# A change to a kernel

A Trainium2 kernel in raw Bass. Each change is traced through the code before it is run; then its result is given, and at the end why.

## The inputs

From the reference program:

~~~python
kernel_name = 'mk_adj_resnorm_d1_adj_r2_1de125'
_drawn_inputs = setup_inputs
def setup_inputs(seed: int=0):
    np.random.seed(seed)
    _w = jnp.asarray
    def _rec_inputs():
        import jax
        import jax.numpy as jnp
        _gk = jax.random.key(seed)
        x = -0.0005207 + 1.001 * jax.random.normal(jax.random.fold_in(_gk, 1), (2048, 256), jnp.float32)
        _a = jax.random.bernoulli(jax.random.fold_in(_gk, 2), 0.0078125, (2048, 2048))
        adj = _a.astype(jnp.int32)
        return (x, adj)
    x, adj = _rec_inputs()
    def _L0_gnn_setup():
        import jax, jax.numpy as jnp
        import numpy as np
        N = 2048
        STATE_DIM = 256
        OUTPUT_DIM = 256
        N_STEPS = 5
        W_STD = 0.02
        def _lin_params(key, out_dim, in_dim):
            W = jax.random.normal(key, (out_dim, in_dim), dtype=jnp.float32) * W_STD
            b = jnp.zeros((out_dim,), dtype=jnp.float32)
            return (W, b)
        key = jax.random.key(seed)
        ks = jax.random.split(key, 10)
        prop_state = jax.random.normal(ks[0], (N, STATE_DIM), dtype=jnp.float32)
        A = jax.random.randint(ks[1], (N, N), 0, 2, dtype=jnp.int64)
        in_W, in_b = _lin_params(ks[2], STATE_DIM, STATE_DIM)
        out_W, out_b = _lin_params(ks[3], STATE_DIM, STATE_DIM)
        r_W, r_b = _lin_params(ks[4], STATE_DIM, 3 * STATE_DIM)
        z_W, z_b = _lin_params(ks[5], STATE_DIM, 3 * STATE_DIM)
        h_W, h_b = _lin_params(ks[6], STATE_DIM, 3 * STATE_DIM)
        o1_W, o1_b = _lin_params(ks[7], STATE_DIM, STATE_DIM)
        o2_W, o2_b = _lin_params(ks[8], OUTPUT_DIM, STATE_DIM)
        return {'prop_state': prop_state, 'A': A, 'in_W': in_W, 'in_b': in_b, 'out_W': out_W, 'out_b': out_b, 'r_W': r_W, 'r_b': r_b, 'z_W': z_W, 'z_b': z_b, 'h_W': h_W, 'h_b': h_b, 'o1_W': o1_W, 'o1_b': o1_b, 'o2_W': o2_W, 'o2_b': o2_b}
    _L0_gnn_all = _L0_gnn_setup()
    _L0_gnn_in = {k: v for k, v in _L0_gnn_all.items() if k in ('in_W', 'in_b', 'out_W', 'out_b', 'r_W', 'r_b', 'z_W', 'z_b', 'h_W', 'h_b', 'o1_W', 'o1_b', 'o2_W', 'o2_b')}
    del _L0_gnn_all
    return {'x': x, 'adj': adj, 'L0_gnn_in_W': _L0_gnn_in['in_W'], 'L0_gnn_in_b': _L0_gnn_in['in_b'], 'L0_gnn_out_W': _L0_gnn_in['out_W'], 'L0_gnn_out_b': _L0_gnn_in['out_b'], 'L0_gnn_r_W': _L0_gnn_in['r_W'], 'L0_gnn_r_b': _L0_gnn_in['r_b'], 'L0_gnn_z_W': _L0_gnn_in['z_W'], 'L0_gnn_z_b': _L0_gnn_in['z_b'], 'L0_gnn_h_W': _L0_gnn_in['h_W'], 'L0_gnn_h_b': _L0_gnn_in['h_b'], 'L0_gnn_o1_W': _L0_gnn_in['o1_W'], 'L0_gnn_o1_b': _L0_gnn_in['o1_b'], 'L0_gnn_o2_W': _L0_gnn_in['o2_W'], 'L0_gnn_o2_b': _L0_gnn_in['o2_b']}
def setup_inputs(seed=0):
    import zlib
    import numpy as np
    out = dict(_drawn_inputs(seed))
    spreads = {'L0_gnn_in_b': (0.0, 0.1),
     'L0_gnn_out_b': (0.0, 0.1),
     'L0_gnn_r_b': (0.0, 0.8),
     'L0_gnn_z_b': (0.0, 0.8),
     'L0_gnn_h_b': (0.0, 0.797),
     'L0_gnn_o1_b': (0.0, 0.1),
     'L0_gnn_o2_b': (0.0, 0.1)}
    factors = {'L0_gnn_r_W': 8.0}
    for name, (base, spread) in spreads.items():
        noise = np.random.default_rng([zlib.crc32(name.encode()), seed]).standard_normal(out[name].shape)
        drawn = base * np.exp(spread * noise) if base else spread * noise
        out[name] = jnp.asarray(drawn.astype(out[name].dtype))
    for name, factor in factors.items():
        out[name] = (out[name] * factor).astype(out[name].dtype)
    return out
~~~

## The kernel

This version passes the check below.

~~~python
import concourse.bass as bass
from concourse import mybir
from contextlib import ExitStack
F32 = mybir.dt.float32
F16 = mybir.dt.float16
F8 = mybir.dt.float8e4
I32 = mybir.dt.int32
U32 = mybir.dt.uint32
ACT = mybir.ActivationFunctionType
ALU = mybir.AluOpType
AX = mybir.AxisListType.X
RMAX = bass.bass_isa.ReduceOp.max
RADD = bass.bass_isa.ReduceOp.add
P = 128
N = 2048
D = 256
STEPS = 5
FT = D // P
JT = N // P
CW = 512
CH = N // CW
JC = CW // P
KT = 3 * FT
GD = 3 * D
GT = GD // P
STG = 3
JH = JT - JC
JQ = JT - 2
TOP = 2.0 ** 14
PSC = 1.0 / N
EXP_BITS = 0x7F800000
LN_EPS = 1e-5
NEWTON = 3
PASSES = ((0, 0), (0, 1), (1, 0))
def gnn_program(nc, x, x_t, adj, adj_t, io_w, gate_w, o_w, bias, o2_b, out):
    ctx = ExitStack()
    with ctx:
        def sb(name, shape, dt):
            return ctx.enter_context(nc.sbuf_tensor(name, shape, dt))
        def sem(name):
            return ctx.enter_context(nc.semaphore(name))
        a8 = sb("a8", [P, JT, N], F8)
        at_words = sb("at_words", [P, JT * N // 4], F32)
        at8 = at_words[:, :].bitcast(F8).rearrange("p (j n) -> p j n", j=JT)
        x_nat = at_words[:, JT * N // 8:].rearrange("p (j f) -> p j f", f=D)
        x_words = at_words[:, JT * N // 8:]
        v_part = x_words[:, 0:2 * GD].rearrange("p (d m) -> p d m", d=2)
        v_sum = x_words[:, 2 * GD:4 * GD].rearrange("p (d m) -> p d m", d=2)
        state_n = sb("state_n", [P, JT, 2, D], F16)
        state_t = sb("state_t", [P, FT, N], F32)
        split_t = sb("split_t", [P, 2, FT, N], F16)
        w16 = sb("w16", [P, KT, 2, GD], F16)
        o16 = sb("o16", [P, FT, 2, 2 * D], F16)
        pq_words = sb("pq_words", [P, CH * 2 * FT * CW], F32)
        pq = pq_words[:, :].bitcast(F16).rearrange("p (c q s n) -> p c q s n", c=CH, q=2 * FT, s=2)
        slot_words = 2 * FT * CW
        gw = pq_words[:, 0:KT * GD].rearrange("p (k m) -> p k m", k=KT)
        fold = pq_words[:, KT * GD:KT * GD + 2 * FT * GD].rearrange("p (k m) -> p k m", k=2 * FT)
        next_n = pq_words[:, slot_words:slot_words + JH * D].bitcast(F16) \
            .rearrange("p (j s f) -> p j s f", j=JH, s=2)
        y = pq_words[:, 3 * slot_words:4 * slot_words].rearrange("p (b j f) -> p b j f", b=2, j=JC)
        hid = pq_words[:, slot_words:slot_words + FT * CW].rearrange("p (k n) -> p k n", k=FT)
        hid16 = pq_words[:, slot_words + FT * CW:slot_words + 2 * FT * CW].bitcast(F16) \
            .rearrange("p (k s n) -> p k s n", k=FT, s=2)
        deg_words = sb("deg_words", [P, 2 * N // 2], F32)
        deg = deg_words[:, :].bitcast(F16).rearrange("p (d n) -> p d n", d=2)
        iow = deg_words[:, 0:2 * FT * D].rearrange("p (k m) -> p k m", k=2 * FT)
        ow = deg_words[:, 2 * FT * D:].rearrange("p (k m) -> p k m", k=FT)
        diag_words = sb("diag_words", [P, 2 * JT * P // 2], F32)
        diag = diag_words[:, :].bitcast(F16).rearrange("p (d j m) -> p d j m", d=2, j=JT)
        b2_all = diag_words[:, 0:D]
        tmp = sb("tmp", [P, STG * N], F32)
        stage = tmp[:, :].bitcast(I32).rearrange("p (s n) -> p s n", s=STG)
        pre = tmp[:, 0:3 * CW].rearrange("p (b n) -> p b n", b=3)
        r_buf = tmp[:, 3 * CW:5 * CW].rearrange("p (f n) -> p f n", f=FT)
        z_buf = tmp[:, 5 * CW:7 * CW].rearrange("p (f n) -> p f n", f=FT)
        h_buf = tmp[:, 7 * CW:9 * CW].rearrange("p (f n) -> p f n", f=FT)
        rs16 = tmp[:, 9 * CW:11 * CW].bitcast(F16).rearrange("p (s f n) -> p s f n", s=2, f=FT)
        ident = sb("ident", [P, P], F16)
        ones = sb("ones", [P, P], F16)
        bias_sb = sb("bias_sb", [P, 12], F32)
        degc = sb("degc", [P, 2, JT], F32)
        vdeg = sb("vdeg", [P, 2, GT], F32)
        mx = sb("mx", [P, 12], F32)
        mall = sb("mall", [P, 6], F32)
        scal = sb("scal", [P, 12], F32)
        ln_st = sb("ln_st", [P, JC, 6], F32)
        ln_mv = sb("ln_mv", [P, JC, 2], F32)
        ln_t = sb("ln_t", [P, 4, JC], F32)
        PX, SIG, PW, OMG, OMGP, UG, UO1, UO2, OM1, OM2, T0, T1 = [scal[:, i:i + 1] for i in range(12)]
        bank = [ctx.enter_context(nc.psum_tensor(f"bank{i}", [P, CW], F32)) for i in range(8)]
        gate_bank = bank[4:7]
        tr_bank = bank[7]
        tr16 = tr_bank[:, :].bitcast(F16).rearrange("p (j s f) -> p j s f", j=JC, s=2)
        s_gws, s_ow, s_bias, s_b2 = [sem(n) for n in ("s_gws", "s_ow", "s_bias", "s_b2")]
        s_gwp = [sem(f"s_gwp{k}") for k in range(2 * FT)]
        s_xt = [sem("s_xt0"), sem("s_xt1")]
        s_x = [sem(f"s_x{c}") for c in range(CH)]
        s_adj = [sem(f"s_adj{i}") for i in range(STG)]
        s_cast = sem("s_cast")
        s_const0, s_const = sem("s_const0"), sem("s_const")
        s_mx, s_mall = sem("s_mx"), sem("s_mall")
        s_sc = sem("s_sc")
        s_snh, s_snl = sem("s_snh"), sem("s_snl")
        s_vpart, s_vsum, s_vdeg = sem("s_vpart"), sem("s_vsum"), sem("s_vdeg")
        s_fold, s_fev = sem("s_fold"), sem("s_fev")
        s_wh, s_wl = sem("s_wh"), sem("s_wl")
        s_q0, s_q0h, s_q0l = sem("s_q0"), sem("s_q0h"), sem("s_q0l")
        s_p0, s_p0h, s_p0l = sem("s_p0"), sem("s_p0h"), sem("s_p0l")
        s_diag, s_dg, s_deg = sem("s_diag"), sem("s_dg"), sem("s_deg")
        s_pq, s_pqh, s_pql = sem("s_pq"), sem("s_pqh"), sem("s_pql")
        s_gate = sem("s_gate")
        s_c0, s_c1 = sem("s_c0"), sem("s_c1")
        s_pre = sem("s_pre")
        s_act = sem("s_act")
        s_rs, s_rsh, s_rsl = sem("s_rs"), sem("s_rsh"), sem("s_rsl")
        s_keep, s_zh, s_new = sem("s_keep"), sem("s_zh"), sem("s_new")
        s_sh, s_sl = sem("s_sh"), sem("s_sl")
        s_tr, s_nat = sem("s_tr"), sem("s_nat")
        s_cur = sem("s_cur")
        s_o1, s_hid, s_hh, s_hl = sem("s_o1"), sem("s_hid"), sem("s_hh"), sem("s_hl")
        s_o2, s_y, s_ln, s_norm = sem("s_o2"), sem("s_y"), sem("s_ln"), sem("s_norm")
        s_xr = [sem("s_xr0"), sem("s_xr1")]
        s_xb = sem("s_xb")
        s_out = [sem("s_out0"), sem("s_out1")]
        def cols(c):
            return slice(c * CW, (c + 1) * CW)
        def feat(f):
            return slice(f * P, (f + 1) * P)
        def head_rows(c, j):
            return bank[j][:, 0:D] if c == CH - 1 else bank[6 + j // 2][:, (j % 2) * D:(j % 2 + 1) * D]
        def p0_bank(c, f):
            return (2 * FT + 2 * c + f) % 8
        def store_rows(sp, c):
            for h in range(2):
                sp.wait_ge(s_norm, JC * c + 2 * h + 2)
                sp.dma_start(out.rearrange("(j p) f -> p j f", p=P)[:, c * JC + 2 * h:c * JC + 2 * h + 2, :],
                             y[:, c % 2, 2 * h:2 * h + 2, :]).then_inc(s_out[c % 2], 16)
        block = ctx.enter_context(nc.Block())
        @block.sync
        def _(sp):
            io_v = io_w.rearrange("(k p) m -> p k m", p=P)
            gw_v = gate_w.rearrange("(k p) m -> p k m", p=P)
            x_v = x.rearrange("(j p) f -> p j f", p=P)
            for d in range(2):
                for k in range(FT * d, FT * (d + 1)):
                    sp.dma_start(iow[:, k, :], io_v[:, k, :]).then_inc(s_gwp[k], 16)
                    sp.dma_start(gw[:, k, :], gw_v[:, k, :]).then_inc(s_gwp[k], 16)
            sp.dma_start(bias_sb[:, :], bias).then_inc(s_bias, 16)
            for c in range(CH):
                sp.dma_start(x_nat[:, c * JC:(c + 1) * JC, :], x_v[:, c * JC:(c + 1) * JC, :]) \
                    .then_inc(s_x[c], 16)
            def load_rows(k):
                src = adj if k < JT else adj_t
                if k >= STG:
                    sp.wait_ge(s_cast, k - STG + 1)
                sp.dma_start(stage[:, k % STG, :], src[(k % JT) * P:(k % JT + 1) * P, :]) \
                    .then_inc(s_adj[k % STG], 16)
            for k in range(2 * JT):
                load_rows(k)
                if k in (3, 5):
                    i = 2 * FT + (k - 3) // 2
                    sp.dma_start(gw[:, i, :], gw_v[:, i, :]).then_inc(s_gws, 16)
                if k == JT + 1:
                    sp.dma_start(ow, o_w.rearrange("(k p) m -> p k m", p=P)).then_inc(s_ow, 16)
                if k in (11, 15, 19, 23):
                    f, half = (k - 11) // 8, (k - 11) // 4 % 2
                    ns = slice(half * N // 2, (half + 1) * N // 2)
                    sp.dma_start(state_t[:, f, ns], x_t[f * P:(f + 1) * P, ns]).then_inc(s_xt[f], 16)
            sp.wait_ge(s_dg, 8)
            sp.dma_start(b2_all, o2_b.partition_broadcast(P)).then_inc(s_b2, 16)
            sp.wait_ge(s_gate, GT * CH)
            for c in range(CH):
                if c >= 2:
                    sp.wait_ge(s_out[c % 2], 32)
                sp.dma_start(y[:, c % 2, :, :], x_v[:, c * JC:(c + 1) * JC, :]).then_inc(s_xr[c % 2], 16)
                if c >= 1:
                    store_rows(sp, c - 1)
            store_rows(sp, CH - 1)
            sp.wait_ge(s_out[0], 16 * CH)
            sp.wait_ge(s_out[1], 16 * CH)
        @block.gpsimd
        def _(pool):
            nc.gpsimd.memset(ident[:, :], 0.0).then_inc(s_const0, 1)
            nc.gpsimd.memset(ones[:, :], 1.0).then_inc(s_const, 1)
            pool.wait_ge(s_const0, 1)
            nc.gpsimd.affine_select(out=ident[:, :], in_=ident[:, :], compare_op=ALU.not_equal, fill=1.0, base=0,
                                    pattern=[[-1, P]], channel_multiplier=1).then_inc(s_const, 1)
            pool.wait_ge(s_mx, 1)
            nc.gpsimd.partition_all_reduce(mall[:, 0:1], mx[:, 0:1], P, RMAX).then_inc(s_mall, 1)
            pool.wait_ge(s_mx, 2)
            nc.gpsimd.partition_all_reduce(mall[:, 1:3], mx[:, 1:3], P, RMAX).then_inc(s_mall, 1)
            pool.wait_ge(s_vpart, 4)
            nc.gpsimd.partition_all_reduce(v_sum[:, :, :], v_part[:, :, :], P, RADD).then_inc(s_vsum, 1)
            pool.wait_ge(s_mx, 3)
            nc.gpsimd.partition_all_reduce(mall[:, 3:5], mx[:, 3:5], P, RMAX).then_inc(s_mall, 1)
            pool.wait_ge(s_b2, 16)
            for c in range(CH):
                pool.wait_ge(s_xr[c % 2], 16 * (c // 2 + 1))
                for j in range(JC):
                    last = nc.gpsimd.tensor_tensor(y[:, c % 2, j, :], y[:, c % 2, j, :], b2_all, ALU.add)
                last.then_inc(s_xb, 1)
        @block.scalar
        def _(act):
            def fold_out(d):
                act.wait_ge(s_fold, d + 1)
                for k in range(FT):
                    nc.scalar.copy(fold[:, FT * d + k, 0:CW], bank[FT * d + k][:, :])
                    last = nc.scalar.copy(fold[:, FT * d + k, CW:GD], bank[4 + d][:, k * D:(k + 1) * D])
                last.then_inc(s_fev, 1)
            def cast_rows(k):
                act.wait_ge(s_adj[k % STG], 16 * (k // STG + 1))
                if k == JT + JT // 2:
                    act.wait_ge(s_vdeg, 1)
                dst = a8 if k < JT else at8
                nc.scalar.activation(dst[:, k % JT, :], stage[:, k % STG, :], ACT.Copy,
                                     accum_out=degc[:, k // JT, k % JT:k % JT + 1], saturate=False) \
                    .then_inc(s_cast, 1)
            fold_out(0)
            cast_rows(0)
            fold_out(1)
            for k in range(1, JT):
                cast_rows(k)
            act.wait_ge(s_wl, 2)
            cast_rows(JT)
            for c in range(CH):
                for f in range(FT):
                    act.wait_ge(s_q0, 2 * c + f + 1)
                    nc.scalar.activation(pq[:, c, FT + f, 0, :], bank[2 * c + f][:, :], ACT.Copy, scale=PSC) \
                        .then_inc(s_q0h, 1)
            for k in range(JT + 1, 2 * JT):
                cast_rows(k)
            for c in range(CH):
                for f in range(FT):
                    act.wait_ge(s_p0, 2 * c + f + 1)
                    nc.scalar.activation(pq[:, c, f, 0, :], bank[p0_bank(c, f)][:, :], ACT.Copy, scale=PSC) \
                        .then_inc(s_p0h, 1)
            def pq_hi(n, q):
                act.wait_ge(s_pq, 4 * (n - CH) + q + 1)
                nc.scalar.activation(pq[:, 0, q, 0, :], bank[q][:, :], ACT.Copy, scale=PSC).then_inc(s_pqh, 1)
            def nat_out(n, c, f, direct):
                dst = state_n if direct or c == CH - 1 else next_n
                act.wait_ge(s_tr, 2 * n + f + 1)
                nc.scalar.copy(dst[:, c * JC:(c + 1) * JC, :, feat(f)], tr16).then_inc(s_nat, 1)
            def gate_act(n, gi):
                dst = (r_buf, z_buf, h_buf)[gi // FT]
                act.wait_ge(s_pre, GT * n + gi + 1)
                nc.scalar.activation(dst[:, gi % FT, :], pre[:, gi % 3, :], ACT.Tanh if gi >= 2 * FT else ACT.Sigmoid,
                                     bias=bias_sb[:, 4 + gi:5 + gi], scale=UG).then_inc(s_act, 1)
            def gates(n, c, between=False):
                gate_act(n, 0)
                gate_act(n, 1)
                gate_act(n, 2)
                for f in range(FT):
                    gate_act(n, 3 + f)
                    if between:
                        nat_out(n - 1, c - 1, f, True)
                gate_act(n, 5)
            def head_act(c):
                for m in range(FT):
                    act.wait_ge(s_o1, FT * c + m + 1)
                    nc.scalar.activation(hid[:, m, :], bank[4 + m][:, :], ACT.Tanh,
                                         bias=bias_sb[:, 10 + m:11 + m], scale=UO1).then_inc(s_hid, 1)
            def step(t, last, first_direct):
                for c in range(CH):
                    n = CH * t + c
                    if c == 0:
                        nat_out(n - 1, CH - 1, 0, first_direct)
                        nat_out(n - 1, CH - 1, 1, first_direct)
                    pq_hi(n, 0)
                    if c > 0 and not last:
                        nat_out(n - 1, c - 1, 0, False)
                    if c > 0 and last:
                        head_act(c - 1)
                    pq_hi(n, 1)
                    if c > 0 and not last:
                        nat_out(n - 1, c - 1, 1, False)
                    pq_hi(n, 2)
                    pq_hi(n, 3)
                    gates(n, c)
                if last:
                    head_act(CH - 1)
            act.wait_ge(s_bias, 16)
            for c in range(CH):
                gates(c, c, between=c > 0)
            with act.Fori(1, STEPS - 1) as t:
                step(t, False, True)
            step(STEPS - 1, True, True)
        @block.vector
        def _(dve):
            chain = [0]
            def link(ins):
                chain[0] += 1
                ins.then_inc(s_sc, 1)
                dve.wait_ge(s_sc, chain[0])
            for c in range(CH):
                dve.wait_ge(s_x[c], 16)
                last = nc.vector.tensor_reduce(mx[:, 8 + c:9 + c], x_nat[:, c * JC:(c + 1) * JC, :],
                                               mybir.AxisListType.XY, ALU.max, apply_absolute_value=True)
            link(last)
            nc.vector.tensor_reduce(mx[:, 0:1], mx[:, 8:12], AX, ALU.max).then_inc(s_mx, 1)
            dve.wait_ge(s_mall, 1)
            link(nc.vector.tensor_scalar(T0, mall[:, 0:1], 1.0, None, ALU.max))
            link(nc.vector.tensor_scalar(PX.bitcast(U32), T0.bitcast(U32), EXP_BITS, None, ALU.bitwise_and))
            link(nc.vector.reciprocal(T1, PX))
            link(nc.vector.tensor_scalar(SIG, T1, TOP, None, ALU.mult))
            for c in range(CH):
                nc.vector.tensor_scalar(state_n[:, c * JC:(c + 1) * JC, 0, :], x_nat[:, c * JC:(c + 1) * JC, :], SIG,
                                        None, ALU.mult).then_inc(s_snh, 1)
                dve.wait_ge(s_snh, c + 1)
                for j in range(c * JC, (c + 1) * JC):
                    nc.vector.scalar_tensor_tensor(state_n[:, j, 1, :], x_nat[:, j, :], SIG, state_n[:, j, 0, :],
                                                   ALU.mult, ALU.subtract).then_inc(s_snl, 1)
            dve.wait_ge(s_bias, 16)
            for d in range(2):
                dve.wait_ge(s_gwp[FT * d], 32)
                nc.vector.tensor_scalar(v_part[:, d, :], gw[:, FT * d, :], bias_sb[:, FT * d:FT * d + 1], None,
                                        ALU.mult).then_inc(s_vpart, 1)
                dve.wait_ge(s_vpart, 2 * d + 1)
                dve.wait_ge(s_gwp[FT * d + 1], 32)
                nc.vector.scalar_tensor_tensor(v_part[:, d, :], gw[:, FT * d + 1, :],
                                               bias_sb[:, FT * d + 1:FT * d + 2], v_part[:, d, :],
                                               ALU.mult, ALU.add).then_inc(s_vpart, 1)
            dve.wait_ge(s_fev, 2)
            nc.vector.tensor_reduce(mx[:, 1:2], fold, mybir.AxisListType.XY, ALU.max, apply_absolute_value=True)
            dve.wait_ge(s_gws, 32)
            nc.vector.tensor_reduce(mx[:, 2:3], gw[:, 2 * FT:, :], mybir.AxisListType.XY, ALU.max,
                                    apply_absolute_value=True).then_inc(s_mx, 1)
            dve.wait_ge(s_mall, 2)
            link(nc.vector.tensor_scalar(T0, mall[:, 1:2], 1.0 / PSC, 1e-30, ALU.mult, ALU.max))
            link(nc.vector.tensor_tensor(T1, T0, mall[:, 2:3], ALU.max))
            link(nc.vector.tensor_scalar(PW.bitcast(U32), T1.bitcast(U32), EXP_BITS, None, ALU.bitwise_and))
            link(nc.vector.reciprocal(T0, PW))
            link(nc.vector.tensor_scalar(OMG, T0, TOP, None, ALU.mult))
            link(nc.vector.tensor_scalar(OMGP, T0, TOP / PSC, None, ALU.mult))
            link(nc.vector.tensor_scalar(UG, PW, PX, 1.0 / (TOP * TOP), ALU.mult, ALU.mult))
            def split_raw(done, dst, src, scale):
                nc.vector.tensor_scalar(dst[0], src, scale, None, ALU.mult).then_inc(s_wh, 1)
                dve.wait_ge(s_wh, done)
                nc.vector.scalar_tensor_tensor(dst[1], src, scale, dst[0], ALU.mult, ALU.subtract).then_inc(s_wl, 1)
            split_raw(1, [w16[:, 0:2 * FT, i, :] for i in range(2)], fold, OMGP)
            split_raw(2, [w16[:, 2 * FT:, i, :] for i in range(2)], gw[:, 2 * FT:, :], OMG)
            def lo_of_psum(c, q, src, done):
                return nc.vector.scalar_tensor_tensor(pq[:, c, q, 1, :], src[:, :], PSC, pq[:, c, q, 0, :],
                                                      ALU.mult, ALU.subtract).then_inc(done, 1)
            dve.wait_ge(s_const, 2)
            def make_diag(d):
                dve.wait_ge(s_cast, JT * (d + 1))
                for j in range(JT):
                    last = nc.vector.tensor_scalar(diag[:, d, j, :], ident[:, :], degc[:, d, j:j + 1], None, ALU.mult)
                last.then_inc(s_diag, 1)
            dve.wait_ge(s_vsum, 1)
            for d in range(2):
                for m in range(GT):
                    part = v_part[:, d, feat(m)]
                    last = nc.vector.scalar_tensor_tensor(part, v_sum[:, d, feat(m)], 1.0, ident[:, :],
                                                          ALU.mult, ALU.mult, accum_out=vdeg[:, d, m:m + 1])
            last.then_inc(s_vdeg, 1)
            dve.wait_ge(s_vdeg, 1)
            link(nc.vector.tensor_scalar(vdeg[:, :, :], vdeg[:, :, :], SIG, OMG, ALU.mult, ALU.mult))
            for c in range(CH):
                for f in range(FT):
                    dve.wait_ge(s_q0h, 2 * c + f + 1)
                    lo_of_psum(c, FT + f, bank[2 * c + f], s_q0l)
            make_diag(0)
            dve.wait_ge(s_ow, 16)
            nc.vector.tensor_reduce(mx[:, 3:4], ow[:, :, 0:D], mybir.AxisListType.XY, ALU.max,
                                    apply_absolute_value=True)
            nc.vector.tensor_reduce(mx[:, 4:5], ow[:, :, D:2 * D], mybir.AxisListType.XY, ALU.max,
                                    apply_absolute_value=True).then_inc(s_mx, 1)
            dve.wait_ge(s_mall, 3)
            for src, om, un in ((mall[:, 3:4], OM1, UO1), (mall[:, 4:5], OM2, UO2)):
                link(nc.vector.tensor_scalar(T0, src, 1e-30, None, ALU.max))
                link(nc.vector.tensor_scalar(un.bitcast(U32), T0.bitcast(U32), EXP_BITS, None, ALU.bitwise_and))
                link(nc.vector.reciprocal(T1, un))
                link(nc.vector.tensor_scalar(om, T1, TOP, None, ALU.mult))
            link(nc.vector.tensor_scalar(T0, UO1, PX, 1.0 / (TOP * TOP), ALU.mult, ALU.mult))
            link(nc.vector.tensor_copy(UO1, T0))
            link(nc.vector.tensor_scalar(T1, UO2, 1.0 / (TOP * TOP), None, ALU.mult))
            link(nc.vector.tensor_copy(UO2, T1))
            for i, om in enumerate((OM1, OM2)):
                ms = slice(i * D, (i + 1) * D)
                split_raw(3 + i, [o16[:, :, h, ms] for h in range(2)], ow[:, :, ms], om)
            for f in range(FT):
                dve.wait_ge(s_xt[f], 32)
                split_raw(5 + f, [split_t[:, h, f, :] for h in range(2)], state_t[:, f, :], SIG)
            make_diag(1)
            def p0_lo(c, f):
                dve.wait_ge(s_p0h, 2 * c + f + 1)
                lo_of_psum(c, f, bank[p0_bank(c, f)], s_p0l)
            def deg_out(d):
                for c in range(CH):
                    dve.wait_ge(s_dg, CH * d + c + 1)
                    nc.vector.tensor_copy(deg[:, d, cols(c)], bank[4 + c][:, :]).then_inc(s_deg, 1)
            for c in range(CH):
                p0_lo(c, 0)
                if c >= CH - 2:
                    deg_out(c - (CH - 2))
                p0_lo(c, 1)
            dve.wait_ge(s_deg, 2 * CH)
            def degree_part(n, c, gi):
                g = GT * n + gi
                slot = pre[:, gi % 3, :]
                if not (isinstance(n, int) and n == 0 and gi < 3):
                    dve.wait_ge(s_act, g - 2)
                nc.vector.tensor_scalar(slot, deg[:, 0, cols(c)], vdeg[:, 0, gi:gi + 1], None, ALU.mult) \
                    .then_inc(s_c0, 1)
                dve.wait_ge(s_c0, g + 1)
                nc.vector.scalar_tensor_tensor(slot, deg[:, 1, cols(c)], vdeg[:, 1, gi:gi + 1], slot,
                                               ALU.mult, ALU.add).then_inc(s_c1, 1)
            def gate_pre(n, gi):
                g = GT * n + gi
                slot = pre[:, gi % 3, :]
                dve.wait_ge(s_c1, g + 1)
                dve.wait_ge(s_gate, g + 1)
                nc.vector.tensor_tensor(slot, gate_bank[gi % 3][:, :], slot, ALU.add).then_inc(s_pre, 1)
            def split(dst, src, k, hi_done, lo_done, scale):
                nc.vector.tensor_scalar(dst[0], src, scale, None, ALU.mult).then_inc(hi_done, 1)
                dve.wait_ge(hi_done, k)
                nc.vector.scalar_tensor_tensor(dst[1], src, scale, dst[0], ALU.mult, ALU.subtract) \
                    .then_inc(lo_done, 1)
            def reset_part(n, c, f):
                k = FT * n + f + 1
                dve.wait_ge(s_act, GT * n + f + 1)
                nc.vector.tensor_tensor(r_buf[:, f, :], r_buf[:, f, :], state_t[:, f, cols(c)], ALU.mult) \
                    .then_inc(s_rs, 1)
                dve.wait_ge(s_rs, k)
                split([rs16[:, i, f, :] for i in range(2)], r_buf[:, f, :], k, s_rsh, s_rsl, SIG)
            def keep_part(n, c, f):
                dve.wait_ge(s_act, GT * n + 2 + f + 1)
                nc.vector.scalar_tensor_tensor(r_buf[:, f, :], z_buf[:, f, :], 1.0, state_t[:, f, cols(c)],
                                               ALU.subtract, ALU.mult).then_inc(s_keep, 1)
            def update(n, c, f):
                k = FT * n + f + 1
                dve.wait_ge(s_act, GT * n + 4 + f + 1)
                nc.vector.tensor_tensor(z_buf[:, f, :], z_buf[:, f, :], h_buf[:, f, :], ALU.mult).then_inc(s_zh, 1)
                dve.wait_ge(s_zh, k)
                dve.wait_ge(s_keep, k)
                nc.vector.tensor_tensor(state_t[:, f, cols(c)], z_buf[:, f, :], r_buf[:, f, :], ALU.subtract) \
                    .then_inc(s_new, 1)
                dve.wait_ge(s_new, k)
                split([split_t[:, i, f, cols(c)] for i in range(2)], state_t[:, f, cols(c)], k, s_sh, s_sl, SIG)
            def gates(n, c):
                for f in range(FT):
                    degree_part(n, c, f)
                for f in range(FT):
                    gate_pre(n, f)
                for f in range(FT):
                    reset_part(n, c, f)
                for f in range(FT):
                    degree_part(n, c, FT + f)
                    gate_pre(n, FT + f)
                for f in range(FT):
                    keep_part(n, c, f)
                for f in range(FT):
                    degree_part(n, c, 2 * FT + f)
                for f in range(FT):
                    gate_pre(n, 2 * FT + f)
                    update(n, c, f)
            def head_split(c):
                for m in range(FT):
                    dve.wait_ge(s_hid, FT * c + m + 1)
                    split([hid16[:, m, i, :] for i in range(2)], hid[:, m, :], FT * c + m + 1, s_hh, s_hl, TOP)
            ln_chain = [0]
            def ln_link(ins):
                ln_chain[0] += 1
                ins.then_inc(s_ln, 1)
                dve.wait_ge(s_ln, ln_chain[0])
            def statistics(c, j):
                dve.wait_ge(s_y, JC * c + j + 1)
                return nc.vector.bn_stats(ln_st[:, j, :], y[:, c % 2, j, :])
            def residual(c):
                dve.wait_ge(s_xb, c + 1)
                for j in range(JC):
                    if c == CH - 1 or j % 2 == 0:
                        dve.wait_ge(s_o2, 2 * c + 1 + (j if c == CH - 1 else j // 2))
                    rows = y[:, c % 2, j, :]
                    nc.vector.scalar_tensor_tensor(rows, head_rows(c, j), UO2, rows, ALU.mult, ALU.add) \
                        .then_inc(s_y, 1)
                    if j > 0:
                        statistics(c, j - 1)
                ln_link(statistics(c, JC - 1))
            def layer_norm(c):
                for j in range(JC):
                    last = nc.vector.bn_aggr(ln_mv[:, j, :], ln_st[:, j, :])
                ln_link(last)
                var, a, b, r = [ln_t[:, i, :] for i in range(4)]
                ln_link(nc.vector.tensor_scalar(var, ln_mv[:, :, 1], LN_EPS, None, ALU.add))
                ln_link(nc.vector.tensor_scalar(a.bitcast(U32), var.bitcast(U32), 1, None, ALU.logical_shift_right))
                ln_link(nc.vector.tensor_scalar(r.bitcast(I32), a.bitcast(I32), -1.0, float(0x5F3759DF),
                                                ALU.mult, ALU.add))
                for _ in range(NEWTON):
                    ln_link(nc.vector.tensor_tensor(a, r, r, ALU.mult))
                    ln_link(nc.vector.scalar_tensor_tensor(b, a, -0.5, var, ALU.mult, ALU.mult))
                    ln_link(nc.vector.scalar_tensor_tensor(r, b, 1.5, r, ALU.add, ALU.mult))
                for j in range(JC):
                    nc.vector.tensor_scalar(y[:, c % 2, j, :], y[:, c % 2, j, :], ln_mv[:, j, 0:1], ln_t[:, 3, j:j + 1],
                                            ALU.subtract, ALU.mult).then_inc(s_norm, 1)
            def pq_lo(n, q):
                dve.wait_ge(s_pqh, 4 * (n - CH) + q + 1)
                lo_of_psum(0, q, bank[q], s_pql)
            def step(t, last):
                for c in range(CH):
                    n = CH * t + c
                    pq_lo(n, 0)
                    if last and c > 0:
                        head_split(c - 1)
                    pq_lo(n, 1)
                    pq_lo(n, 2)
                    if last and c > 0:
                        residual(c - 1)
                        layer_norm(c - 1)
                    pq_lo(n, 3)
                    if c == CH - 1 and not last:
                        dve.wait_ge(s_nat, 2 * n)
                        nc.vector.tensor_copy(state_n[:, 0:JH, :, :], next_n).then_inc(s_cur, 1)
                    gates(n, c)
                if last:
                    head_split(CH - 1)
                    residual(CH - 1)
                    layer_norm(CH - 1)
            for c in range(CH):
                gates(c, c)
            with dve.Fori(1, STEPS - 1) as t:
                step(t, False)
            step(STEPS - 1, True)
        @block.tensor
        def _(pe):
            for d in range(2):
                wide = [(bank[FT * d + k][:, :], k, 0, CW) for k in range(FT)]
                narrow = [(bank[4 + d][:, k * D:(k + 1) * D], k, CW, GD) for k in range(FT)]
                order = [(p, ct) for ct in range(FT) for p in wide] + [(p, ct) for p in narrow for ct in range(FT)]
                for (dst, k, lo, hi), ct in order:
                    pe.wait_ge(s_gwp[FT * d + ct], 32)
                    last = nc.tensor.matmul(dst, iow[:, FT * d + ct, feat(k)], gw[:, FT * d + ct, lo:hi],
                                            start=ct == 0, stop=ct == FT - 1)
                last.then_inc(s_fold, 1)
            def adj_mm(dst, adj8, j, part, f, c):
                return nc.tensor.matmul(dst[:, :], state_n[:, j, part, feat(f)], adj8[:, j, cols(c)],
                                        start=j == 0 and part == 0, stop=j == JT - 1 and part == 1)
            pe.wait_ge(s_fev, 1)
            for j in range(JQ):
                pe.wait_ge(s_snl, j + 1)
                pe.wait_ge(s_cast, j + 1)
                for b in (0, 1, 4, 6, 7, 2, 3, 5):
                    if j == 0 and b == 2:
                        pe.wait_ge(s_fev, 2)
                    for part in range(2):
                        adj_mm(bank[b], a8, j, part, b % 2, b // 2)
            pe.wait_ge(s_snl, JT)
            pe.wait_ge(s_cast, JT)
            for c in range(CH):
                for f in range(FT):
                    for j in range(JQ, JT):
                        for part in range(2):
                            last = adj_mm(bank[2 * c + f], a8, j, part, f, c)
                    last.then_inc(s_q0, 1)
            for j in range(JQ):
                pe.wait_ge(s_cast, JT + j + 1)
                for c in (2, 3, 0, 1):
                    for f in range(FT):
                        if j == 0:
                            pe.wait_ge(s_q0h, p0_bank(c, f) + 1)
                            pe.wait_ge(s_q0l, p0_bank(c, f) + 1)
                        for part in range(2):
                            adj_mm(bank[p0_bank(c, f)], at8, j, part, f, c)
            pe.wait_ge(s_cast, 2 * JT)
            def spread_degrees(d):
                pe.wait_ge(s_diag, d + 1)
                for c in range(CH):
                    if d == 0:
                        pe.wait_ge(s_p0h, c + 1)
                        pe.wait_ge(s_p0l, c + 1)
                    else:
                        pe.wait_ge(s_deg, c + 1)
                    nc.tensor.matmul(bank[4 + c][:, :], ones[:, :], diag[:, d, c * JC:(c + 1) * JC, :],
                                     start=True, stop=True).then_inc(s_dg, 1)
            pe.wait_ge(s_const, 2)
            for c in range(CH):
                for f in range(FT):
                    for j in range(JQ, JT):
                        for part in range(2):
                            last = adj_mm(bank[p0_bank(c, f)], at8, j, part, f, c)
                    last.then_inc(s_p0, 1)
                    if c >= CH - 2 and f == 0:
                        spread_degrees(c - (CH - 2))
            def products(n, c, q, tiles):
                for j in tiles:
                    for part in range(2):
                        last = adj_mm(bank[q], (at8, a8)[q // FT], j, part, q % FT, c)
                if tiles[-1] == JT - 1:
                    last.then_inc(s_pq, 1)
            def gate_tile(n, c, gi, slot, ready):
                dst = gate_bank[gi % 3]
                adj_k = [0, 1, 2, 3]
                state_k = [4, 5]
                order = state_k + adj_k if gi < 2 * FT else adj_k + state_k
                for i, k in enumerate(order):
                    if k < 2 * FT and gi == 0:
                        ready(k)
                    if k >= 2 * FT and gi == 2 * FT:
                        pe.wait_ge(s_rsl, FT * n + k - 2 * FT + 1)
                    for wp, xp in PASSES:
                        if k < 2 * FT:
                            rhs = pq[:, slot, k, xp, :]
                        elif gi < 2 * FT:
                            rhs = split_t[:, xp, k - 2 * FT, cols(c)]
                        else:
                            rhs = rs16[:, xp, k - 2 * FT, :]
                        last = nc.tensor.matmul(dst[:, :], w16[:, k, wp, feat(gi)], rhs,
                                                start=i == 0 and (wp, xp) == PASSES[0],
                                                stop=i == KT - 1 and (wp, xp) == PASSES[-1])
                last.then_inc(s_gate, 1)
            def transposes(n, c, f):
                pe.wait_ge(s_sl, FT * n + f + 1)
                if isinstance(n, int) and n == 0 and f == 0:
                    pe.wait_ge(s_deg, 2 * CH)
                else:
                    pe.wait_ge(s_nat, 2 * n + f)
                for j in range(JC):
                    for part in range(2):
                        last = nc.tensor.transpose(tr16[:, j, part, :],
                                                   split_t[:, part, f, c * CW + j * P:c * CW + (j + 1) * P],
                                                   ident[:, :])
                last.then_inc(s_tr, 1)
            def head_hidden(c):
                n = CH * (STEPS - 1) + c
                for k in range(FT):
                    pe.wait_ge(s_sl, FT * n + k + 1)
                    for m in range(FT):
                        for wp, xp in PASSES:
                            last = nc.tensor.matmul(bank[4 + m][:, :], o16[:, k, wp, feat(m)],
                                                    split_t[:, xp, k, cols(c)],
                                                    start=k == 0 and (wp, xp) == PASSES[0],
                                                    stop=k == FT - 1 and (wp, xp) == PASSES[-1])
                        if k == FT - 1:
                            last.then_inc(s_o1, 1)
            def head_out(c):
                if 0 < c < CH - 1:
                    pe.wait_ge(s_y, JC * c)
                groups = [[(j, k)] for j in range(JC) for k in range(FT)] if c < CH - 1 else \
                    [[(j, k) for j in range(JC)] for k in range(FT)]
                for group in groups:
                    for j, k in group:
                        if j == 0:
                            pe.wait_ge(s_hl, FT * c + k + 1)
                        for wp, xp in PASSES:
                            last = nc.tensor.matmul(head_rows(c, j), hid16[:, k, xp, j * P:(j + 1) * P],
                                                    o16[:, k, wp, D:2 * D],
                                                    start=k == 0 and (wp, xp) == PASSES[0],
                                                    stop=k == FT - 1 and (wp, xp) == PASSES[-1])
                        if k == FT - 1 and (c == CH - 1 or j % 2):
                            last.then_inc(s_o2, 1)
            def gates(n, c, slot, ready, last_step=False, between=None):
                for gi in range(GT):
                    if isinstance(n, int) and n == 0 and gi < 3:
                        pe.wait_ge(s_deg, CH + gi + 1)
                    else:
                        pe.wait_ge(s_pre, GT * n + gi - 2)
                    if last_step and c > 0 and gi < 2:
                        pe.wait_ge(s_hid, FT * (c - 1) + gi + 1)
                    if last_step and c > 0 and gi == 2:
                        pe.wait_ge(s_y, JC * c - 2)
                    gate_tile(n, c, gi, slot, ready)
                    if between:
                        between(gi)
            def step(t, last):
                for c in range(CH):
                    n = CH * t + c
                    if c == 0:
                        pe.wait_ge(s_nat, 2 * n)
                        pe.nop(nofuse=True)
                    for q in range(2 * FT):
                        products(n, c, q, range(JH if c == 0 else 0, JT))
                        if c > 0 and not last and q < FT:
                            transposes(n - 1, c - 1, q)
                        if c > 0 and last and q == 0:
                            head_hidden(c - 1)
                        if c > 0 and last and q == 2:
                            head_out(c - 1)
                    def ready(k):
                        pe.wait_ge(s_pqh, 4 * (n - CH) + k + 1)
                        pe.wait_ge(s_pql, 4 * (n - CH) + k + 1)
                    gates(n, c, 0, ready, last_step=last)
                if not last:
                    pe.wait_ge(s_cur, t)
                    pe.nop(nofuse=True)
                    start_step(n)
            def start_step(n):
                for q in range(2 * FT):
                    products(n + 1, 0, q, range(0, JH))
                    if q in (1, 2):
                        transposes(n, CH - 1, q - 1)
            pe.wait_ge(s_wl, 6)
            for c in range(CH):
                def ready(k):
                    if k < FT:
                        pe.wait_ge(s_p0h, 2 * c + k + 1)
                        pe.wait_ge(s_p0l, 2 * c + k + 1)
                def between(gi):
                    if c > 0 and gi in (3, 4):
                        transposes(c - 1, c - 1, gi - 3)
                gates(c, c, c, ready, between=between)
            pe.wait_ge(s_nat, 2 * (CH - 1))
            start_step(CH - 1)
            with pe.Fori(1, STEPS - 1) as t:
                step(t, False)
            step(STEPS - 1, True)
            head_hidden(CH - 1)
            head_out(CH - 1)
def kernel(x, adj, L0_gnn_in_W, L0_gnn_in_b, L0_gnn_out_W, L0_gnn_out_b, L0_gnn_r_W, L0_gnn_r_b, L0_gnn_z_W,
           L0_gnn_z_b, L0_gnn_h_W, L0_gnn_h_b, L0_gnn_o1_W, L0_gnn_o1_b, L0_gnn_o2_W, L0_gnn_o2_b):
    import numpy as np
    import concourse.bacc as bacc
    from concourse.bass_utils import run_bass_kernel_spmd
    x, adj = np.asarray(x), np.asarray(adj)
    gates = [np.asarray(w) for w in (L0_gnn_r_W, L0_gnn_z_W, L0_gnn_h_W)]
    biases = (L0_gnn_in_b, L0_gnn_out_b, L0_gnn_r_b, L0_gnn_z_b, L0_gnn_h_b, L0_gnn_o1_b)
    arrays = {
        "x": x,
        "x_t": x.T,
        "adj": adj,
        "adj_t": adj.T,
        "io_w": np.concatenate([np.asarray(L0_gnn_in_W), np.asarray(L0_gnn_out_W)], axis=0),
        "gate_w": np.concatenate([w.T for w in gates], axis=1),
        "o_w": np.concatenate([np.asarray(L0_gnn_o1_W).T, np.asarray(L0_gnn_o2_W).T], axis=1),
        "bias": np.concatenate([np.asarray(b).reshape(FT, P).T for b in biases], axis=1),
        "o2_b": np.asarray(L0_gnn_o2_b),
    }
    arrays = {name: np.ascontiguousarray(a) for name, a in arrays.items()}
    nc = bacc.Bacc("TRN2", target_bir_lowering=False, num_devices=1)
    args = [nc.dram_tensor(f"in_{name}", a.shape, mybir.dt.from_np(a.dtype), kind="ExternalInput").ap()
            for name, a in arrays.items()]
    out = nc.dram_tensor("out", (N, D), F32, kind="ExternalOutput").ap()
    gnn_program(nc, *args, out)
    r = run_bass_kernel_spmd(nc, [{f"in_{name}": a for name, a in arrays.items()}], core_ids=[0])
    return r.results[0]["out"]
~~~

## The check

Each version is built for the chip and then run in the instruction-level simulator with its race detector on. The run must end, and the outputs must be finite and agree with the reference within bounds. A version can fail by a data race, a semaphore race, a deadlock, NaN or inf, wrong values, a read of memory that it has not written, or a refusal by the build. The simulator fills memory that was never written with NaN and refuses most reads of bytes that still belong to an earlier tile.

## Change 1, to the kernel above

~~~diff
--- before.py
+++ after.py
@@ -78,6 +78,7 @@
         rs16 = tmp[:, 9 * CW:11 * CW].bitcast(F16).rearrange("p (s f n) -> p s f n", s=2, f=FT)
         ident = sb("ident", [P, P], F16)
         ones = sb("ones", [P, P], F16)
+        ident32 = sb("ident32", [P, P], F32)
         bias_sb = sb("bias_sb", [P, 12], F32)
         degc = sb("degc", [P, 2, JT], F32)
         vdeg = sb("vdeg", [P, 2, GT], F32)
@@ -91,14 +92,14 @@
         bank = [ctx.enter_context(nc.psum_tensor(f"bank{i}", [P, CW], F32)) for i in range(8)]
         gate_bank = bank[4:7]
         tr_bank = bank[7]
-        tr16 = tr_bank[:, :].bitcast(F16).rearrange("p (j s f) -> p j s f", j=JC, s=2)
+        tr32 = tr_bank[:, :].rearrange("p (j f) -> p j f", j=JC)
         s_gws, s_ow, s_bias, s_b2 = [sem(n) for n in ("s_gws", "s_ow", "s_bias", "s_b2")]
         s_gwp = [sem(f"s_gwp{k}") for k in range(2 * FT)]
         s_xt = [sem("s_xt0"), sem("s_xt1")]
         s_x = [sem(f"s_x{c}") for c in range(CH)]
         s_adj = [sem(f"s_adj{i}") for i in range(STG)]
         s_cast = sem("s_cast")
-        s_const0, s_const = sem("s_const0"), sem("s_const")
+        s_const0, s_const, s_id32 = sem("s_const0"), sem("s_const"), sem("s_id32")
         s_mx, s_mall = sem("s_mx"), sem("s_mall")
         s_sc = sem("s_sc")
         s_snh, s_snl = sem("s_snh"), sem("s_snl")
@@ -116,7 +117,7 @@
         s_rs, s_rsh, s_rsl = sem("s_rs"), sem("s_rsh"), sem("s_rsl")
         s_keep, s_zh, s_new = sem("s_keep"), sem("s_zh"), sem("s_new")
         s_sh, s_sl = sem("s_sh"), sem("s_sl")
-        s_tr, s_nat = sem("s_tr"), sem("s_nat")
+        s_tr, s_nat, s_natl = sem("s_tr"), sem("s_nat"), sem("s_natl")
         s_cur = sem("s_cur")
         s_o1, s_hid, s_hh, s_hl = sem("s_o1"), sem("s_hid"), sem("s_hh"), sem("s_hl")
         s_o2, s_y, s_ln, s_norm = sem("s_o2"), sem("s_y"), sem("s_ln"), sem("s_norm")
@@ -186,6 +187,8 @@
             pool.wait_ge(s_const0, 1)
             nc.gpsimd.affine_select(out=ident[:, :], in_=ident[:, :], compare_op=ALU.not_equal, fill=1.0, base=0,
                                     pattern=[[-1, P]], channel_multiplier=1).then_inc(s_const, 1)
+            pool.wait_ge(s_const, 2)
+            nc.gpsimd.tensor_copy(ident32[:, :], ident[:, :]).then_inc(s_id32, 1)
             pool.wait_ge(s_mx, 1)
             nc.gpsimd.partition_all_reduce(mall[:, 0:1], mx[:, 0:1], P, RMAX).then_inc(s_mall, 1)
             pool.wait_ge(s_mx, 2)
@@ -241,7 +244,8 @@
             def nat_out(n, c, f, direct):
                 dst = state_n if direct or c == CH - 1 else next_n
                 act.wait_ge(s_tr, 2 * n + f + 1)
-                nc.scalar.copy(dst[:, c * JC:(c + 1) * JC, :, feat(f)], tr16).then_inc(s_nat, 1)
+                nc.scalar.activation(dst[:, c * JC:(c + 1) * JC, 0, feat(f)], tr32, ACT.Identity, scale=SIG) \
+                    .then_inc(s_nat, 1)
             def gate_act(n, gi):
                 dst = (r_buf, z_buf, h_buf)[gi // FT]
                 act.wait_ge(s_pre, GT * n + gi + 1)
@@ -440,7 +444,13 @@
                     .then_inc(s_new, 1)
                 dve.wait_ge(s_new, k)
                 split([split_t[:, i, f, cols(c)] for i in range(2)], state_t[:, f, cols(c)], k, s_sh, s_sl, SIG)
-            def gates(n, c):
+            def nat_lo(n, c, f, direct):
+                dst = state_n if direct or c == CH - 1 else next_n
+                rows = dst[:, c * JC:(c + 1) * JC, :, feat(f)]
+                dve.wait_ge(s_nat, 2 * n + f + 1)
+                nc.vector.scalar_tensor_tensor(rows[:, :, 1, :], tr32, SIG, rows[:, :, 0, :],
+                                               ALU.mult, ALU.subtract).then_inc(s_natl, 1)
+            def gates(n, c, between=False):
                 for f in range(FT):
                     degree_part(n, c, f)
                 for f in range(FT):
@@ -450,6 +460,8 @@
                 for f in range(FT):
                     degree_part(n, c, FT + f)
                     gate_pre(n, FT + f)
+                    if between:
+                        nat_lo(n - 1, c - 1, f, True)
                 for f in range(FT):
                     keep_part(n, c, f)
                 for f in range(FT):
@@ -499,20 +511,27 @@
             def pq_lo(n, q):
                 dve.wait_ge(s_pqh, 4 * (n - CH) + q + 1)
                 lo_of_psum(0, q, bank[q], s_pql)
-            def step(t, last):
+            def step(t, last, first_direct):
                 for c in range(CH):
                     n = CH * t + c
+                    if c == 0:
+                        nat_lo(n - 1, CH - 1, 0, first_direct)
+                        nat_lo(n - 1, CH - 1, 1, first_direct)
                     pq_lo(n, 0)
+                    if c > 0 and not last:
+                        nat_lo(n - 1, c - 1, 0, False)
                     if last and c > 0:
                         head_split(c - 1)
                     pq_lo(n, 1)
+                    if c > 0 and not last:
+                        nat_lo(n - 1, c - 1, 1, False)
                     pq_lo(n, 2)
                     if last and c > 0:
                         residual(c - 1)
                         layer_norm(c - 1)
                     pq_lo(n, 3)
                     if c == CH - 1 and not last:
-                        dve.wait_ge(s_nat, 2 * n)
+                        dve.wait_ge(s_natl, 2 * n)
                         nc.vector.tensor_copy(state_n[:, 0:JH, :, :], next_n).then_inc(s_cur, 1)
                     gates(n, c)
                 if last:
@@ -520,10 +539,10 @@
                     residual(CH - 1)
                     layer_norm(CH - 1)
             for c in range(CH):
-                gates(c, c)
+                gates(c, c, between=c > 0)
             with dve.Fori(1, STEPS - 1) as t:
-                step(t, False)
-            step(STEPS - 1, True)
+                step(t, False, True)
+            step(STEPS - 1, True, True)
         @block.tensor
         def _(pe):
             for d in range(2):
@@ -612,16 +631,16 @@
                                                 stop=i == KT - 1 and (wp, xp) == PASSES[-1])
                 last.then_inc(s_gate, 1)
             def transposes(n, c, f):
-                pe.wait_ge(s_sl, FT * n + f + 1)
+                pe.wait_ge(s_new, FT * n + f + 1)
                 if isinstance(n, int) and n == 0 and f == 0:
                     pe.wait_ge(s_deg, 2 * CH)
+                    pe.wait_ge(s_id32, 1)
                 else:
-                    pe.wait_ge(s_nat, 2 * n + f)
+                    pe.wait_ge(s_natl, 2 * n + f)
                 for j in range(JC):
-                    for part in range(2):
-                        last = nc.tensor.transpose(tr16[:, j, part, :],
-                                                   split_t[:, part, f, c * CW + j * P:c * CW + (j + 1) * P],
-                                                   ident[:, :])
+                    last = nc.tensor.transpose(tr32[:, j, :],
+                                               state_t[:, f, c * CW + j * P:c * CW + (j + 1) * P],
+                                               ident32[:, :])
                 last.then_inc(s_tr, 1)
             def head_hidden(c):
                 n = CH * (STEPS - 1) + c
@@ -668,7 +687,7 @@
                 for c in range(CH):
                     n = CH * t + c
                     if c == 0:
-                        pe.wait_ge(s_nat, 2 * n)
+                        pe.wait_ge(s_natl, 2 * n)
                         pe.nop(nofuse=True)
                     for q in range(2 * FT):
                         products(n, c, q, range(JH if c == 0 else 0, JT))
@@ -701,7 +720,7 @@
                     if c > 0 and gi in (3, 4):
                         transposes(c - 1, c - 1, gi - 3)
                 gates(c, c, c, ready, between=between)
-            pe.wait_ge(s_nat, 2 * (CH - 1))
+            pe.wait_ge(s_natl, 2 * (CH - 1))
             start_step(CH - 1)
             with pe.Fori(1, STEPS - 1) as t:
                 step(t, False)
~~~

### Trace

1. The diff, in order.
 - New SBUF tensor `ident32`, 128 fp32 per partition.
 - `tr16` becomes `tr32`, an fp32 view of bank 7 in shape [P, 4, 128].
 - New semaphores `s_id32` and `s_natl`.
 - GpSimd copies `ident` to `ident32`.
 - ACT `nat_out` writes only half 0, scaled by `SIG`.
 - DVE gains `nat_lo`, which writes half 1. It is called in prologue `gates` and in `step`.
 - The copy of `next_n` waits on `s_natl`.
 - PE `transposes` reads `state_t`, waits on `s_new` and `s_natl`, and issues four fp32 transposes.
 - Two other PE waits move from `s_nat` to `s_natl`.

2. Space in bytes per partition.
 - `a8` 32768 and `at_words` 32768 give 65536. `state_n`, `state_t` and `split_t`, 16384 each, bring 114688.
 - `w16` 18432, `o16` 4096 and `pq_words` 32768 bring 169984. `deg_words` and `diag_words`, 8192 each, bring 186368.
 - `tmp` 24576 brings 210944, and `ident` with `ones` brings 211456. The small tensors are 48+128+48+48+24+48+96+32+64 = 536, giving 211992.
 - With `ident32` the total is 212504. The Trainium skill's SBUF page gives about 208 KiB usable, 212992 bytes. Rounding the small tensors to 32 bytes adds 72, for 212576. It fits, narrowly.

3. Operands. The transpose takes fp32 data, an fp32 identity and an fp32 output, and 4*128 fp32 is exactly one 2 KiB bank. ACT and DVE read that bank and write fp16 to SBUF, so no narrow PSUM write arises. `scale=SIG` is a [P, 1] SBUF operand. GpSimd touches only SBUF, after `pool.wait_ge(s_const, 2)`, which covers both the memset of `ones` and the affine_select. The first PE use is n=0, f=0, behind `pe.wait_ge(s_id32, 1)`. Nothing here refuses or reads unwritten bytes.

4. Values. The old path split `SIG*state` and then transposed the halves. The new one transposes the state, then forms fp16(SIG*x) and SIG*x minus that. The same two halves reach `state_n`, so the arithmetic agrees.

5. Does dropping `s_sl` from `transposes` expose `split_t` to the gate matmuls? At t=1, c=0, PE waits for `s_natl` at 8. The eighth increment comes from `nat_lo(3, 3, 1, ...)`, placed on DVE after all of the prologue's `split` calls. The Trainium skill's PSUM page describes the VectorE queue as strict FIFO, so the earlier lo writes lie before that increment. `head_hidden` keeps its own `s_sl` wait. The suspicion closes.

6. Can bank 7 be overwritten while DVE reads it? `transposes` for f=1 of n=0 waits for `s_natl` 1, and later ones wait for 2n+f. `nat_lo` waits for `s_nat` 2n+f+1, so ACT has finished reading before DVE reads. The order is PE, ACT, DVE, PE, with a semaphore at each edge.

7. Prologue chunk c=0: `between` is false on ACT and DVE, and PE's `between(gi)` does nothing at c=0. DVE produces `s_pre` 1 to 6, ACT consumes them, and PE runs its six gate tiles. `s_new` reaches 2. No `nat_lo` runs, and both `s_nat` and `s_natl` stay at 0.

8. Prologue chunk c=1, n=1, on DVE: `gates(c, c, between=c > 0)`. The first two `gate_pre` calls take `s_pre` to 7 and 8. After the reset parts the loop is
 `degree_part(n, c, FT + f)`, `gate_pre(n, FT + f)`, `if between: nat_lo(n - 1, c - 1, f, True)`.
 Trip f=0 runs gate_pre(1, 2), which raises `s_pre` to 9, and then `nat_lo(0, 0, 0, True)`. That waits with `dve.wait_ge(s_nat, 2 * n + f + 1)`, n being 0 there, so for `s_nat` 1. Is that increment reachable while DVE stands here?

9. ACT in the same chunk: `gate_act(n, 0)`, `gate_act(n, 1)` and `gate_act(n, 2)` wait for `s_pre` 7, 8 and 9, all met. Then `for f in range(FT): gate_act(n, 3 + f)` followed by `nat_out(n - 1, c - 1, f, True)`. Trip f=0 first runs gate_act(1, 3), waiting for `s_pre >= GT * n + gi + 1` = 6+3+1 = 10. The first `s_nat` increment is in the `nat_out` behind that wait.

10. The tenth `s_pre` increment is gate_pre(1, 3), DVE's f=1 trip, behind `nat_lo(0, 0, 0, True)`. So DVE holds at `s_nat` 0 against 1, and ACT holds at `s_pre` 9 against 10. Each queue runs its waits in program order, and neither semaphore has another producer: only `nat_out` raises `s_nat`, only `gate_pre` raises `s_pre`.

11. Could PE break the cycle? Its tile gi=3 waits for `s_pre` 6+3-2 = 7, which is met. Then `transposes(0, 0, 0)` waits for `s_new` 1, `s_deg` 8 and `s_id32` 1, all met, and raises `s_tr` to 1. ACT never reaches its wait on it. Tile gi=4 needs `s_pre` 8 and tile gi=5 needs 9. The gi=4 tile also passes its `s_rsl` waits, because the reset parts come before `nat_lo`. Then `transposes(0, 0, 1)` waits for `s_natl` 1 and stops. PE supplies neither missing increment.

12. The steady-state placement differs. ACT runs `pq_hi(n, 0)`, `nat_out` 0, `pq_hi(n, 1)`, `nat_out` 1, and DVE runs `pq_lo(n, 0)`, `nat_lo` 0, `pq_lo(n, 1)`, `nat_lo` 1. Each `nat_lo` waits on ACT work, and that work, with the PE transposes that its `s_tr` wait needs, depends on nothing DVE still owes. At c=0 of a step both engines begin with the natural-layout work, so that place has no cycle. The `next_n` copy waits for `s_natl` 2n, which DVE itself raised earlier in that step.

13. Weighing: the ordering, bank, operand and value checks close, and space fits with under 500 bytes to spare. The cycle in steps 8 to 11 depends on no timing and is met in the second prologue chunk, before any output is written. The forecast is a hang with VectorE and ScalarE waiting on each other.

Verdict before the run: it deadlocks (chance of passing: 3 in 100).

### Result

The version deadlocked.

~~~text
DeadlockException: Deadlock detected!
simulate(): machine quiescent with 67 timeline(s) still parked — deadlock:
  core 0 I-1039: parked on SemWait { wait: SyncWait { sync_type: semaphore, id: 159, ant_name: Some("s_nat"), wait_mode: sem_ge_imm, wait_value: Some(1), wait_reg: None }, receive_overhead_ns: 7 }
  core 0 I-136: parked on SemWait { wait: SyncWait { sync_type: semaphore, id: 145, ant_name: Some("s_gate"), wait_mode: sem_ge_imm, wait_value: Some(24), wait_reg: None }, receive_overhead_ns: 0 }
  core 0 I-180: parked on SemWait { wait: SyncWait { sync_type: semaphore, id: 170, ant_name: Some("s_xr0"), wait_mode: sem_ge_imm, wait_value: Some(16), wait_reg: None }, receive_overhead_ns: 35 }
[cut]
~~~

## Trying a fix

Steps 8 to 10 found it: I-1039, parked on `s_nat` at 1, matches `nat_lo(0, 0, 0, True)`; the `s_gate` 24 and `s_xr0` 16 waits are likely downstream, and the list is cut. Each `nat_lo` must follow the `gate_pre` that ACT needs before its `nat_out`: tiles 3 and 4.

~~~diff
--- before.py
+++ after.py
@@ -461,12 +461,12 @@
                     degree_part(n, c, FT + f)
                     gate_pre(n, FT + f)
+                for f in range(FT):
+                    keep_part(n, c, f)
+                for f in range(FT):
+                    degree_part(n, c, 2 * FT + f)
+                for f in range(FT):
+                    gate_pre(n, 2 * FT + f)
                     if between:
                         nat_lo(n - 1, c - 1, f, True)
-                for f in range(FT):
-                    keep_part(n, c, f)
-                for f in range(FT):
-                    degree_part(n, c, 2 * FT + f)
-                for f in range(FT):
-                    gate_pre(n, 2 * FT + f)
                     update(n, c, f)
             def head_split(c):
~~~

`nat_lo` 0 now follows `gate_pre` 4, so ACT can pass gates 3 and 4. PE computes tile 4 before the second transposes, whose `s_natl` wait `nat_lo` 0 meets; tile 5 then follows, and `nat_lo` 1 needs only `gate_act` 4. Each prologue chunk after the first still adds two to `s_natl`, and space is unchanged. The remaining risk is a fault in the fp32 transpose or the loops that the early hang hid. Chance of passing: 88 in 100.

The patched version passed the check.

The run confirms that the printed program, loops included, ends within bounds once `nat_lo` is moved; the patched version was not run on a chip. The patch cures the fault. It places the first `nat_lo` behind the keep parts and `gate_pre` 4 as well, later than the cycle requires: its `nat_out` needs only `gate_pre` 3 of the two. "`nat_lo` 1 needs only `gate_act` 4" is false: its `nat_out` also waits for the `s_tr` increment of the second transposes.

## Why change 1 failed

The deciding rule comes from the code: each engine executes its waits in program order, and neither semaphore of the cycle has another producer. Before the change, DVE had no natural-layout work in prologue `gates`, so it had no wait of its own on `s_nat` there and could go on to the gate input that ACT needed next. The Trainium skill's page on debugging hangs lists an unsatisfiable set of semaphore waits as a cause of hangs, so a chip would hang too.

The trace in hindsight. The forecast was right. Steps 8 to 10 decided it, and step 11 rightly excluded PE as a way out. Recounted: 212504 bytes unrounded and 212576 rounded, against about 208 KiB. The patched version's simulator pass, with `nat_lo` itself unchanged, agrees with the closures on space, operands, bank 7, the dropped `s_sl` wait and the steady-state order of step 12, as far as the check goes; nothing here shows a run on a chip.

To carry over. When half of an evacuation moves to a second engine, line up the program order of every engine involved around the new wait: the increment it needs must not stand, directly or through a third engine, behind a wait that this second engine satisfies only later. Check the prologue and the loop body separately.
